# A change to a kernel

A Trainium2 kernel in raw Bass. Each change is traced through the code before it is run; then its result is given, and at the end why.

## The inputs

From the reference program:

~~~python
kernel_name = 'mk_gnn_resnorm_d1_gnn_r8_84e603'
_drawn_inputs = setup_inputs
def setup_inputs(seed: int=0):
    np.random.seed(seed)
    _w = jnp.asarray
    def _rec_inputs():
        import jax
        import jax.numpy as jnp
        _gk = jax.random.key(seed)
        x = -0.0003713 + 1 * jax.random.normal(jax.random.fold_in(_gk, 1), (6250, 128), jnp.float32)
        _s = jax.random.randint(jax.random.fold_in(_gk, 2), (50000,), 0, 6250, jnp.int32)
        _d = jax.random.randint(jax.random.fold_in(_gk, 3), (50000,), 0, 6250, jnp.int32)
        _loop = jnp.arange(6250, dtype=jnp.int32)
        src = jnp.concatenate([_s, _d, _loop])
        dst = jnp.concatenate([_d, _s, _loop])
        _o = jnp.argsort(dst, stable=True)
        src = src[_o]
        dst = dst[_o]
        edge_attr_128 = 9.41057e-06 + 1 * jax.random.normal(jax.random.fold_in(_gk, 11), (106250, 128), jnp.float32)
        return (x, src, dst, edge_attr_128)
    x, src, dst, edge_attr_128 = _rec_inputs()
    def _L0_gnn_setup():
        import jax, jax.numpy as jnp
        import numpy as np
        HIDDEN = 128
        HEADS = 8
        HEAD_DIM = HIDDEN // HEADS
        N_NODES = 12500
        N_EDGES = 200000
        key = jax.random.key(seed)
        ks = jax.random.split(key, 12)
        s = 1.0 / np.sqrt(HIDDEN)
        inp = {'x': jax.random.normal(ks[0], (N_NODES, HIDDEN), dtype=jnp.float32), 'edge_index': jax.random.randint(ks[1], (2, N_EDGES), 0, N_NODES, dtype=jnp.int32), 'edge_emb': jax.random.normal(ks[2], (N_EDGES, HIDDEN), dtype=jnp.float32), 'q_w': jax.random.uniform(ks[3], (HIDDEN, HIDDEN), jnp.float32, -s, s), 'q_b': jax.random.uniform(ks[4], (HIDDEN,), jnp.float32, -s, s), 'k_w': jax.random.uniform(ks[5], (HIDDEN, HIDDEN), jnp.float32, -s, s), 'k_b': jax.random.uniform(ks[6], (HIDDEN,), jnp.float32, -s, s), 'v_w': jax.random.uniform(ks[7], (HIDDEN, HIDDEN), jnp.float32, -s, s), 'v_b': jax.random.uniform(ks[8], (HIDDEN,), jnp.float32, -s, s), 'out_w': jax.random.uniform(ks[9], (HIDDEN, HIDDEN), jnp.float32, -s, s), 'out_b': jax.random.uniform(ks[10], (HIDDEN,), jnp.float32, -s, s), 'eb_w': jax.random.uniform(ks[11], (HEADS, HIDDEN), jnp.float32, -s, s), 'eb_b': jnp.zeros((HEADS,), dtype=jnp.float32)}
        return inp
    _L0_gnn_all = _L0_gnn_setup()
    _L0_gnn_in = {k: v for k, v in _L0_gnn_all.items() if k in ('q_w', 'q_b', 'k_w', 'k_b', 'v_w', 'v_b', 'out_w', 'out_b', 'eb_w', 'eb_b')}
    del _L0_gnn_all
    return {'x': x, 'src': src, 'dst': dst, 'edge_attr_128': edge_attr_128, 'L0_gnn_q_w': _L0_gnn_in['q_w'], 'L0_gnn_q_b': _L0_gnn_in['q_b'], 'L0_gnn_k_w': _L0_gnn_in['k_w'], 'L0_gnn_k_b': _L0_gnn_in['k_b'], 'L0_gnn_v_w': _L0_gnn_in['v_w'], 'L0_gnn_v_b': _L0_gnn_in['v_b'], 'L0_gnn_out_w': _L0_gnn_in['out_w'], 'L0_gnn_out_b': _L0_gnn_in['out_b'], 'L0_gnn_eb_w': _L0_gnn_in['eb_w'], 'L0_gnn_eb_b': _L0_gnn_in['eb_b']}
def setup_inputs(seed=0):
    import zlib
    import numpy as np
    out = dict(_drawn_inputs(seed))
    spreads = {'L0_gnn_eb_b': (0.0, 0.8)}
    factors = {'L0_gnn_q_b': 8.0, 'L0_gnn_k_b': 8.0}
    for name, (base, spread) in spreads.items():
        noise = np.random.default_rng([zlib.crc32(name.encode()), seed]).standard_normal(out[name].shape)
        drawn = base * np.exp(spread * noise) if base else spread * noise
        out[name] = jnp.asarray(drawn.astype(out[name].dtype))
    for name, factor in factors.items():
        out[name] = (out[name] * factor).astype(out[name].dtype)
    return out
~~~

## The kernel

This version passes the check below. Parts that the changes do not touch are left out, as marked.

~~~python
from contextlib import ExitStack
import concourse.bass as bass
import concourse.mybir as mybir
P = 128
F32, BF16, I32 = mybir.dt.float32, mybir.dt.bfloat16, mybir.dt.int32
ALU = mybir.AluOpType
ACT = mybir.ActivationFunctionType
AX = mybir.AxisListType
ds = bass.ds
N, D = 6250, 128
E = 106250
H = 8
DH = D // H
EPS = 1e-5
BN = P - 1
B = -(-N // BN)
BC = B + 2
G = 8
EC = E // P
REST = E - EC * P
SI = -(-(EC + 1) // (2 * G)) * 2
CI = SI * G
T = -(-((E + B * (P - 1)) // P) // (2 * G)) * (2 * G)
ST = T // G
ROWS = T * P + G * P
RW = 16
W = H + D
MT = -(-T // P)
MW = H + W
TRASH = B * P + P
BIG = 1.0e30
GH = G * H
FB = 5
assert B % (2 * FB) == 0 and 2 * P * (CI - EC) < ROWS - T * P and SI * G >= EC + 1
def bcast(ap, dim, count):
    shape = list(ap.shape)
    return ap.unsqueeze(dim).broadcast_to(shape[:dim] + [count] + shape[dim:])
def build(nc, x, src, dst, edge, q_w, q_b, k_w, k_b, v_w, v_b, out_w, out_b, eb_w, eb_b, out):
    kv_dram = nc.dram_tensor("kv_rows", [N, 2 * D], F32, kind="Internal").ap()
    rec_dram = nc.dram_tensor("sorted_records", [ROWS, RW], I32, kind="Internal").ap()
    piece_dram = nc.dram_tensor("pieces", [T, W], F32, kind="Internal").ap()
    ends_dram = nc.dram_tensor("segment_ends", [H, T, 4], F32, kind="Internal").ap()
    merge_dram = nc.dram_tensor("merge_rows", [TRASH + MT * P, MW], F32, kind="Internal").ap()
    with ExitStack() as keep:
        sb = lambda name, shape, dt: keep.enter_context(nc.sbuf_tensor(name, shape, dt))
        c = {
# ... lines 47 to 55 left out
            "carrier": keep.enter_context(nc.semaphore("carrier")),
# ... lines 57 to 59 left out
        with ExitStack() as queries:
            q3 = queries.enter_context(nc.sbuf_tensor("q3", [P, B, 3, D], BF16))
            with ExitStack() as ranks:
                rsb = lambda name, shape, dt: ranks.enter_context(nc.sbuf_tensor(name, shape, dt))
# ... lines 64 to 77 left out
def allocators(nc, ctx, stage):
    return (lambda name, shape, dt: ctx.enter_context(nc.sbuf_tensor(f"{stage}_{name}", shape, dt)),
            lambda name, shape, dt: ctx.enter_context(nc.psum_tensor(f"{stage}_{name}", shape, dt)),
            lambda name: ctx.enter_context(nc.semaphore(f"{stage}_{name}")))
# ... lines 82 to 142 left out
        def _(pe):
            pe.wait_ge(w_in, 16 * 10)
            pe.wait_ge(const_done, 7)
            for k in range(4):
                pe.transpose(w_ps[:, k, :], w_raw[:, k, :], c["ident"][:])
            pe.transpose(w_ps[:, 4, 0:H], w_raw[0:H, 4, :], c["ident"][0:H, 0:H]).then_inc(w_turned, 1)
# ... lines 149 to 151 left out
            def then(ins):
                n[0] += 1
                ins.then_inc(split, 1)
                dve.wait_ge(split, n[0])
# ... lines 156 to 202 left out
        def _(sp):
            sp.dma_start(w_rows[:], out_w).then_inc(wo_in, 16)
        @block.vector
        def _(dve):
            dve.wait_ge(wo_in, 16)
            dve.tensor_copy(w_perm[:].rearrange("p (d h) -> p d h", h=H),
                            w_rows[:].rearrange("p (h d) -> p d h", h=H)).then_inc(wo_perm, 1)
            dve.wait_ge(bias_spread, 1)
            dve.tensor_copy(c["b_rows"][:], bias_ps[:])
            dve.wait_ge(wo_turned, 1)
            dve.tensor_copy(c["w_out"][:], wo_ps[:])
        @block.tensor
        def _(pe):
            pe.matmul(bias_ps[:, 0:3 * D], c["ones"][0:1, :], c["b_kvq"][:], start=True, stop=True)
            pe.matmul(bias_ps[:, 3 * D:], c["ones"][0:1, :], c["b_out"][:], start=True, stop=True).then_inc(bias_spread, 1)
            pe.wait_ge(wo_perm, 1)
            pe.transpose(wo_ps[:], w_perm[:], c["ident"][:]).then_inc(wo_turned, 1)
def bucket_rows(dram, k, tail):
    whole = FB - 1 if tail else FB
    by_row = dram[ds(k * (FB * BN), whole * BN), :].rearrange("(j p) d -> p j d", p=BN)
    parts = [(slice(1, 65), by_row[0:64], slice(0, whole)), (slice(65, P), by_row[64:BN], slice(0, whole))]
    if tail:
        at = (B - 1) * BN
        parts.append((slice(1, 1 + N - at), dram[at:N, :].rearrange("(j p) d -> p j d", j=1), slice(FB - 1, FB)))
    return parts
def in_pairs(eng, step, steps, head=1):
    for k in range(head):
        step(k, 0)
        step(k, 1)
    with eng.Fori(head, steps // 2 - 1) as k:
        step(k, 0)
        step(k, 1)
    step(steps // 2 - 1, 0)
    step(steps // 2 - 1, 1)
def one_hots(dve, c, r, hot_lo, hot_hi, s, hot_ready):
    at = ds(s * G, G)
    dve.tensor_tensor(hot_lo, c["iota_g"][:], bcast(r["lo"][:, at], 1, P), ALU.is_equal)
    dve.tensor_tensor(hot_hi, c["iota_g"][:, 0:BC, :], bcast(r["hi"][:, at], 1, BC), ALU.is_equal).then_inc(hot_ready, 1)
def prepare(nc, c, r, q3, cnt, x, kv_dram, rec_dram, merge_dram):
    S = B // FB
    CS = SI // S
# ... lines 244 to 250 left out
    with ExitStack() as ctx:
# ... lines 252 to 275 left out
        def _(sp):
            sp.wait_ge(x_zeroed, 1)
            def step(k, u):
                if not first(k):
                    sp.wait_ge(x_turned, 2 * k + u - 1)
                for p, rows, j in bucket_rows(x, 2 * k + u, end(k, u)):
                    sp.dma_start(x_rows[p, u, j, :], rows).then_inc(x_in[u], 16)
            in_pairs(sp, step, S)
        @block.gpsimd
        def _(pool):
# ... lines 286 to 299 left out
            def step(k, u):
# ... lines 301 to 305 left out
                if not start(k, u):
                    pool.wait_ge(q_part2, s)
                pool.sem_inc(c["carrier"], 1)
                pool.tensor_tensor(q_left[:], q_out[:, u], part(0), ALU.subtract).then_inc(q_rest, 1)
                pool.wait_ge(q_rest, s + 1)
                pool.tensor_copy(part(1), q_left[:]).then_inc(q_part1, 1)
                pool.wait_ge(q_part1, s + 1)
                pool.sem_inc(c["carrier"], 1)
                pool.tensor_tensor(part(2), q_left[:], part(1), ALU.subtract).then_inc(q_part2, 1)
            in_pairs(pool, step, S)
# ... lines 316 to 318 left out
        def _(pe):
            def count_step(i, u):
                pe.wait_ge(hot_ready, i + 1)
                for t in range(G):
                    mm = pe.matmul(cnt_ps[:, 0:BC], hot_lo[:, u, :, t], hot_hi[:, u, :, t], start=False, stop=False)
                mm.then_inc(hot_used, 1)
            def step(k, u):
# ... lines 326 to 335 left out
                for i, part in enumerate(parts):
                    for w in range(2):
                        count_step(s * CS + 2 * i + w, w)
                    for what, j in part:
# ... lines 340 to 349 left out
                        if j == FB - 1:
                            mm.then_inc(ready, 1)
            pe.sem_inc(hot_used, 1)
            pe.wait_ge(zeroed, 1)
            pe.matmul(cnt_ps[:, 0:BC], zerob[:], zerob[:, 0:BC], start=True, stop=False)
# ... lines 355 to 360 left out
            def store(k, u):
                act.wait_ge(kv_added, 2 * k + u + 1)
                for p, rows, j in bucket_rows(kv_dram, 2 * k + u, end(k, u)):
                    act.dma_start(rows, kv_out[p, u, j, :]).then_inc(kv_stored[u], 16)
            def step(k, u):
                s = 2 * k + u
                act.wait_ge(x_turned, s + 1)
                if not start(k, u):
                    act.wait_ge(kv_ready, s)
                act.copy(x_t[:], turn_ps[:, 0:FB, :]).then_inc(x_kept, 1)
                if not start(k, u):
                    store(k - 1 if u == 0 else k, 1 - u)
# ... lines 373 to 378 left out
            def hots(i, w, new):
                if not new:
                    dve.wait_ge(hot_used, i)
                one_hots(dve, c, r, hot_lo[:, w], hot_hi[:, w], i, hot_ready)
            def add_q_bias(k, u):
                s = 2 * k + u
                dve.wait_ge(q_ready, s + 1)
                if not first(k):
                    dve.wait_ge(q_part1, s - 1)
                dve.tensor_tensor(q_out[:, u], q_ps[:, 0:FB, :], bcast(c["b_rows"][:, 2 * D:3 * D], 1, FB), ALU.add).then_inc(q_added, 1)
            def add_kv_bias(k, u):
                s = 2 * k + u
                dve.wait_ge(kv_ready, s + 1)
                if not first(k):
                    dve.wait_ge(kv_stored[u], k * 32)
                dve.tensor_tensor(kv_out[:, u], kv_ps[:, 0:FB, :], bcast(c["b_rows"][:, 0:2 * D], 1, FB), ALU.add).then_inc(kv_added, 1)
# ... lines 395 to 407 left out
            def hot_pair(s, i):
                for w in range(2):
                    hots(s * CS + 2 * i + w, w, False)
# ... lines 411 to 417 left out
def tables(nc, c, r, cnt):
    with ExitStack() as ctx:
# ... lines 420 to 435 left out
        def _(pool):
            pool.memset(onesb[:], 1.0).then_inc(aux, 1)
            pool.iota(first[:, B:BC], [[P * (CI - EC), BC - B]], base=T * P, channel_multiplier=CI - EC,
                      allow_small_or_imprecise_dtypes=True).then_inc(aux, 1)
            pool.iota(iota_t[:], [[1, T]], base=0, channel_multiplier=0,
                      allow_small_or_imprecise_dtypes=True).then_inc(aux, 1)
        @block.vector
        def _(dve):
            n = [0]
            def then(ins):
                n[0] += 1
                ins.then_inc(done, 1)
                dve.wait_ge(done, n[0])
# ... lines 449 to 453 left out
            then(dve.tensor_tensor_scan(last[:], onesb[:], tiles[:], 0.0, ALU.mult, ALU.add))
            dve.sem_inc(last_known, 1)
            then(dve.tensor_tensor(tiles[:], last[:], tiles[:], ALU.subtract))
            then(dve.scalar_tensor_tensor(first[:, 0:B], tiles[:], float(P), tot_ps[:, 256:256 + B], ALU.mult, ALU.add))
            then(dve.tensor_copy(r["start_a"][:], first[:]))
            then(dve.tensor_tensor(r["start_r"][:], first[:], r["start_a"][:], ALU.subtract))
            dve.wait_ge(summed, 2)
            then(dve.tensor_copy(lastc[0:B, :], turn_ps[0:B, 0:1]))
            then(dve.tensor_scalar(ended[0:B, :], iota_t[0:B, :], lastc[0:B, 0:1], None, ALU.is_ge))
            dve.sem_inc(step_done, 1)
            dve.wait_ge(summed, 3)
            then(dve.tensor_scalar(c["bucket_of"][:].rearrange("a (k t) -> a k t", k=2), bkt_ps[0:1, :, 0:half],
                                   float(B - 1), None, ALU.min))
        @block.tensor
        def _(pe):
            pe.matmul(tot_ps[:, 0:BC], c["ones"][:], cnt[:], start=True, stop=True)
            pe.matmul(tot_ps[:, 256:256 + BC], c["belowf"][:], cnt[:], start=True, stop=True).then_inc(summed, 1)
            pe.wait_ge(last_known, 1)
            pe.transpose(turn_ps[0:B, 0:P], last[:], c["ident"][:]).then_inc(summed, 1)
            pe.wait_ge(step_done, 1)
            for k in range(2):
                mm = pe.matmul(bkt_ps[0:1, k, 0:half], c["ones"][0:B, 0:1], ended[0:B, k * half:(k + 1) * half],
                               start=True, stop=True)
            mm.then_inc(summed, 1)
def rank(nc, c, r, edge, rec_dram):
    with ExitStack() as ctx:
        sb, psum, sem = allocators(nc, ctx, "rank")
        edges = sb("edges", [P, 2, G, D], F32)
        edges_t = sb("edges_t", [P, 2, G // 2, P], F32)
        hot_lo = sb("hot_lo", [P, 2, P, G], BF16)
        hot_hi = sb("hot_hi", [P, 2, BC, G], BF16)
        hot_lo_t = sb("hot_lo_t", [P, 2, G, P], BF16)
        before = sb("before", [P, 2, G, P], BF16)
        next_a = sb("next_a", [P, 2, G + 1, BC], BF16)
        next_r = sb("next_r", [P, 2, G + 1, BC], BF16)
        bias_t = sb("bias_t", [GH, P], F32)
        picked = sb("picked", [P, G, BC], F32)
        slotf = sb("slotf", [P, G], F32)
        slot = sb("slot", [P, G], I32)
        within = sb("within", [P, G], I32)
        tile8 = sb("tile8", [P, G], I32)
        group = sb("group", [P, G], I32)
        row = sb("row", [P, 2, G], I32)
        record = sb("record", [P, 2, G, RW], I32)
        turn_ps = psum("turn_ps", [P, G, P], BF16)
        edge_ps = psum("edge_ps", [P, 2, 4, P], F32)
        next_ps = psum("next_ps", [P, 512], F32)
        same_ps = psum("same_ps", [P, 2, 4, P], F32)
        slot_ps = psum("slot_ps", [P, 512], F32)
        bias_ps = psum("bias_ps", [P, 512], F32)
        edges_in = [sem(f"edges_in{u}") for u in range(2)]
        scattered = [sem(f"scattered{u}") for u in range(2)]
        bias_t_kept, bias_turned = sem("bias_t_kept"), sem("bias_turned")
        edges_turned, edges_kept, bias_ready, bias_kept = map(sem, ("edges_turned", "edges_kept", "bias_ready", "bias_kept"))
        hot_ready, lo_turned, lo_kept, same_ready, before_ready = map(
            sem, ("hot_ready", "lo_turned", "lo_kept", "same_ready", "before_ready"))
        next_ready, next_a_kept, next_r_kept, slots_ready = map(
            sem, ("next_ready", "next_a_kept", "next_r_kept", "slots_ready"))
        picked_ready, slotf_ready, slot_ready, bits_ready, joined, rows_ready, meta_kept, table_ready = map(
            sem, ("picked_ready", "slotf_ready", "slot_ready", "bits_ready", "joined", "rows_ready", "meta_kept", "table_ready"))
        block = ctx.enter_context(nc.Block())
        LAST = SI - 1
        tail = EC - LAST * G
        assert 0 < tail < G
        first = lambda k: isinstance(k, int) and k == 0
        end = lambda k, u: isinstance(k, int) and k == SI // 2 - 1 and u == 1
        @block.sync
        def _(sp):
            by_col = edge[0:EC * P, :].rearrange("(p j) d -> p j d", p=P)
            def step(k, u):
                if not first(k):
                    sp.wait_ge(edges_turned, 2 * (2 * (k - 1) + u) + 2)
                if end(k, u):
                    sp.dma_start(edges[:, u, 0:tail, :], by_col[:, LAST * G:EC, :]).then_inc(edges_in[u], 16)
                    sp.dma_start(edges[0:REST, u, tail, :], edge[EC * P:E, :]).then_inc(edges_in[u], 16)
                else:
                    sp.dma_start(edges[:, u, :, :], by_col[:, ds((2 * k + u) * G, G), :]).then_inc(edges_in[u], 16)
            in_pairs(sp, step, SI)
        @block.gpsimd
        def _(pool):
            def step(k, u):
                s = 2 * k + u
                pool.wait_ge(rows_ready, s + 1)
                pool.wait_ge(meta_kept, s + 1)
                pool.wait_ge(bias_kept, s + 1)
                pool.sem_inc(c["carrier"], 1)
                for t in range(G):
                    pool.indirect_dma_start(rec_dram[:, :], bass.IndirectOffsetOnAxis(ap=row[:, u, t:t + 1], axis=0),
                                            record[:, u, t, :], None).then_inc(scattered[u], 16)
            in_pairs(pool, step, SI)
            for u in range(2):
                pool.wait_ge(scattered[u], 16 * G * (SI // 2))
        @block.tensor
        def _(pe):
            def turn_lo(s, u):
                pe.wait_ge(hot_ready, s + 1)
                if not (isinstance(s, int) and s == 0):
                    pe.wait_ge(lo_kept, s)
                for t in range(G):
                    mm = pe.transpose(turn_ps[:, t, :], hot_lo[:, u, :, t], c["identb"][:])
                mm.then_inc(lo_turned, 1)
            def step(k, u):
                s = 2 * k + u
                if first(k) and u == 0:
                    pe.wait_ge(table_ready, 2)
                else:
                    pe.wait_ge(next_r_kept, s)
                base = lambda part: bcast(part[:, 1 - u, G, :], 1, G + 1)
                table = next_ps[:, 0:(G + 1) * BC].rearrange("p (t b) -> p t b", t=G + 1)
                pe.matmul(table, c["identb"][:], base(next_a), start=True, stop=False)
                pe.matmul(table, c["identb"][:], base(next_r), start=False, stop=False)
                for t in range(G):
                    mm = pe.matmul(table[:, t + 1:, :], hot_lo[:, u, :, t], bcast(hot_hi[:, u, :, t], 1, G - t),
                                   start=False, stop=(t == G - 1))
                mm.then_inc(next_ready, 1)
                pe.wait_ge(lo_kept, s + 1)
                for q in range(2):
                    if not (first(k) and u == 0):
                        pe.wait_ge(before_ready, 2 * s - 1 + q)
                    for t in range(4):
                        mm = pe.matmul(same_ps[:, q, t, :], hot_lo_t[:, u, 4 * q + t, :], hot_lo_t[:, u, 4 * q + t, :],
                                       start=True, stop=True)
                    mm.then_inc(same_ready, 1)
                pe.wait_ge(edges_in[u], 16 * (k + 1) + (16 if end(k, u) else 0))
                for q in range(2):
                    if not (first(k) and u == 0):
                        pe.wait_ge(edges_kept, 2 * s - 1 + q)
                    for t in range(4):
                        mm = pe.transpose(edge_ps[:, q, t, :], edges[:, u, 4 * q + t, :], c["ident"][:])
                    mm.then_inc(edges_turned, 1)
                if not end(k, u):
                    turn_lo(s + 1, 1 - u)
                if not (first(k) and u == 0):
                    pe.wait_ge(bias_kept, s)
                pe.sem_inc(c["carrier"], 1)
                o = bias_ps[0:GH, 0:P]
                pe.matmul(o, c["b_eb"][:], c["ones"][0:1, :], start=True, stop=False)
                for t in range(G):
                    if t % 4 == 0:
                        pe.wait_ge(edges_kept, 2 * s + t // 4 + 1)
                        pe.sem_inc(c["carrier"], 1)
                    mm = pe.matmul(o, c["w_eb"][:, t, :], edges_t[:, t // 4, t % 4, :], start=False, stop=(t == G - 1))
                mm.then_inc(bias_ready, 1)
                pe.wait_ge(next_r_kept, s + 1)
                if not (first(k) and u == 0):
                    pe.wait_ge(picked_ready, s)
                for t in range(G):
                    if t % 4 == 0:
                        pe.wait_ge(before_ready, 2 * s + t // 4 + 1)
                    o = slot_ps[:, t * BC:(t + 1) * BC]
                    pe.matmul(o, hot_lo_t[:, u, t, :], next_a[:, u, t, :], start=True, stop=False)
                    pe.matmul(o, hot_lo_t[:, u, t, :], next_r[:, u, t, :], start=False, stop=False)
                    mm = pe.matmul(o, before[:, u, t, :], hot_hi[:, u, :, t], start=False, stop=True)
                mm.then_inc(slots_ready, 1)
                pe.wait_ge(bias_t_kept, s + 1)
                pe.sem_inc(c["carrier"], 1)
                pe.transpose(bias_ps[:, 192:192 + GH], bias_t[:], c["ident"][0:GH, 0:GH]).then_inc(bias_turned, 1)
            turn_lo(0, 0)
            in_pairs(pe, step, SI)
        @block.scalar
        def _(act):
            def keep_lo(s, u):
                act.wait_ge(lo_turned, s + 1)
                act.copy(hot_lo_t[:, u], turn_ps[:]).then_inc(lo_kept, 1)
            def step(k, u):
                s = 2 * k + u
                act.wait_ge(next_ready, s + 1)
                if not first(k):
                    act.wait_ge(slots_ready, s - 1)
                act.copy(next_a[:, u].rearrange("p t b -> p (t b)"), next_ps[:, 0:(G + 1) * BC]).then_inc(next_a_kept, 1)
                for q in range(2):
                    act.wait_ge(edges_turned, 2 * s + q + 1)
                    if not (first(k) and u == 0):
# ... lines 627 to 637 left out
                if not first(k):
                    act.wait_ge(scattered[u], 16 * G * k)
                act.copy(record[:, u, :, 0:H].bitcast(F32), bias_ps[:, 192:192 + GH].rearrange("p (t h) -> p t h", t=G)
                         ).then_inc(bias_kept, 1)
# ... lines 642 to 645 left out
        def _(dve):
            def front(k, u):
                s = 2 * k + u
                for q in range(2):
                    dve.wait_ge(same_ready, 2 * s + q + 1)
                    dve.tensor_tensor(before[:, u, 4 * q:4 * q + 4, :], same_ps[:, q], bcast(c["below"][:], 1, 4),
                                      ALU.mult).then_inc(before_ready, 1)
                dve.wait_ge(next_a_kept, s + 1)
                dve.tensor_tensor(next_r[:, u].rearrange("p t b -> p (t b)"), next_ps[:, 0:(G + 1) * BC],
                                  next_a[:, u].rearrange("p t b -> p (t b)"), ALU.subtract).then_inc(next_r_kept, 1)
            def back(k, s, u, hots):
# ... lines 657 to 661 left out
                if not (isinstance(k, int) and k == 0):
                    dve.wait_ge(scattered[u], 16 * G * k)
                dve.tensor_copy(record[:, u, :, H:H + 3], r["meta"][:, ds(s * G, G), :]).then_inc(meta_kept, 1)
                dve.wait_ge(slotf_ready, s + 1)
# ... lines 666 to 677 left out
            def step(k, u):
                s = 2 * k + u
                if not (first(k) and u == 0):
                    back(k - 1 if u == 0 else k, s - 1, 1 - u, not end(k, u))
                front(k, u)
# ... lines 683 to 689 left out
def buckets(nc, c, engine, s, lo, hi):
    _, values = nc.values_load_multi_w_load_instructions(
        c["bucket_of"][0:1, ds(s * G + lo, hi - lo)], engines=[engine], min_val=0, max_val=B - 1,
        skip_runtime_bounds_check_because="count() bounds them by a min with B - 1")
    return values
def in_fours(eng, step, steps):
    whole = (steps - 4) // 4
    for k in range(2):
        for v in range(4):
            step(k, v)
    with eng.Fori(2, whole) as k:
        for v in range(4):
            step(k, v)
    for s in range(4 * whole, steps):
        step(s // 4, s % 4)
def attend(nc, c, q3, acc, kv_dram, rec_dram, piece_dram, ends_dram):
# ... lines 706 to 710 left out
    last = lambda k, v: fixed(k) and 4 * k + v == ST - 1
    used = lambda k, v: 2 * k + v // 2
    banks = [range(0, 3), range(3, 6), range(6, G)]
    NB = len(banks)
    with ExitStack() as ctx:
        sb, psum, sem = allocators(nc, ctx, "attend")
        rec = sb("rec", [P, 4, G, RW], I32)
        kv = sb("kv", [P, 4, G, 2 * D], F32)
        keyf = sb("keyf", [P, 2, G, H], F32)
        row_b = sb("row_b", [P, 2, G], BF16)
        key_t = sb("key_t", [GH, 2, P], F32)
        reset = sb("reset", [GH, 2, P + 1], F32)
        begun = sb("begun", [GH, 1], F32)
        carried = sb("carried", [GH, P], F32)
        keep = sb("keep", [P, G], F32)
        row_k = sb("row_k", [P, G], BF16)
        off2 = sb("off2", [P, 2, 4, P], BF16)
        hot_t = sb("hot_t", [P, 2, G, P], BF16)
        hot_b = sb("hot_b", [P, P, G], BF16)
        hot = sb("hot", [P, 2, G, P], F32)
        prod = sb("prod", [P, 2, 4, D], F32)
        score = sb("score", [P, 2, G, H], F32)
        run_max = sb("run_max", [GH, P], F32)
        seg_max = sb("seg_max", [GH, 2, P], F32)
        wv = sb("wv", [P, 2, G, W], F32)
        piece = sb("piece", [1, 2, G, W], F32)
        ends = sb("ends", [GH, 2, 4], F32)
        neg_row = sb("neg_row", [P, 1], F32)
        key_ps = psum("key_ps", [P, 512], F32)
        seg_ps = psum("seg_ps", [P, 512], F32)
        lo_ps = psum("lo_ps", [P, 4, P], F32)
        q_ps = psum("q_ps", [P, 2, 4, P], F32)
        sum_ps = psum("sum_ps", [P, NB, 512], F32)
        rec_in = [sem(f"rec_in{v}") for v in range(4)]
        kv_in = [sem(f"kv_in{v}") for v in range(4)]
        ends_out = [sem(f"ends_out{u}") for u in range(2)]
        pieces_out = [sem(f"pieces_out{u}") for u in range(2)]
        cleared, keys_ready, keys_turned, keys_kept, same_ready, reset_ready, shifted, begun_ready = map(
            sem, ("cleared", "keys_ready", "keys_turned", "keys_kept", "same_ready", "reset_ready", "shifted", "begun_ready"))
        carried_ready, carried_turned, keep_ready, row_ready, hot_b_ready, hot_ready, lo_turned, squared, hot_t_ready = map(
            sem, ("carried_ready", "carried_turned", "keep_ready", "row_ready", "hot_b_ready", "hot_ready", "lo_turned",
                  "squared", "hot_t_ready"))
        q_ready, prod_ready, dot_ready, score_ready, scores_turned, run_ready, max_ready, max_turned, rel_ready = map(
            sem, ("q_ready", "prod_ready", "dot_ready", "score_ready", "scores_turned", "run_ready", "max_ready", "max_turned", "rel_ready"))
        exp_ready, weighted, sums_ready, summed, piece_kept, ends_kept = map(
            sem, ("exp_ready", "weighted", "sums_ready", "summed", "piece_kept", "ends_kept"))
        block = ctx.enter_context(nc.Block())
        @block.sync
        def _(sp):
            def load(k, v):
                sp.dma_start(rec[:, v], rec_dram[ds((4 * k + v) * (G * P), G * P), :].rearrange("(p t) w -> p t w", t=G)
                             ).then_inc(rec_in[v], 16)
            def store_pieces(k, v):
                s, u = 4 * k + v, v % 2
                sp.wait_ge(piece_kept, NB * (s + 1))
                sp.dma_start(piece_dram[ds(s * G, G), :].rearrange("(a t) w -> a t w", a=1), piece[:, u]
                             ).then_inc(pieces_out[u], 16)
            def step(k, v):
                s, u = 4 * k + v, v % 2
                if not (fixed(k) and s + 4 >= ST):
                    sp.wait_ge(score_ready, s + 1)
                    sp.sem_inc(c["carrier"], 1)
                    sp.wait_ge(kv_in[v], 16 * G * (k + 1))
                    sp.sem_inc(c["carrier"], 1)
                    load(k + 1, v)
                sp.wait_ge(ends_kept, s + 1)
                sp.dma_start(ends_dram[:, ds(s * G, G), :].rearrange("h t w -> t h w"), ends[:, u, :]).then_inc(ends_out[u], 16)
                if not start(k, v):
                    store_pieces(*behind(k, v))
            for v in range(4):
                load(0, v)
            in_fours(sp, step, ST)
            store_pieces((ST - 1) // 4, (ST - 1) % 4)
            for u in range(2):
                sp.wait_ge(pieces_out[u], 16 * (ST // 2))
                sp.wait_ge(ends_out[u], 16 * (ST // 2))
        @block.gpsimd
        def _(pool):
            def step(k, v):
                s = 4 * k + v
                if not (fixed(k) and k == 0):
                    pool.wait_ge(weighted, s - 3)
                pool.wait_ge(rec_in[v], 16 * (k + 1))
                pool.sem_inc(c["carrier"], 1)
                for t in range(G):
                    pool.indirect_dma_start(kv[:, v, t, :], None, kv_dram[:, :],
                                            bass.IndirectOffsetOnAxis(ap=rec[:, v, t, H + 2:H + 3], axis=0)
                                            ).then_inc(kv_in[v], 16)
            in_fours(pool, step, ST)
        @block.tensor
        def _(pe):
            def turn_keys(k, v):
                s, u = 4 * k + v, v % 2
                pe.wait_ge(keys_ready, s + 1)
                if not start(k, v):
                    pe.wait_ge(keep_ready, s)
                pe.sem_inc(c["carrier"], 1)
                pe.transpose(key_ps[0:GH, 0:P], keyf[:, u].rearrange("p t h -> p (t h)"), c["ident"][:]).then_inc(keys_turned, 1)
                spread_rows(k, v, 0)
            def shift_keys(k, v):
                s, u = 4 * k + v, v % 2
                pe.wait_ge(keys_kept, s + 1)
                pe.sem_inc(c["carrier"], 1)
                pe.matmul(key_ps[0:GH, P:P + 1], c["shift"][:], key_t[:, u, P - 1:P], start=True, stop=False)
                pe.matmul(key_ps[0:GH, P:P + 1], c["wrap"][:], key_t[:, 1 - u, P - 1:P], start=False, stop=True).then_inc(shifted, 1)
            def spread_rows(k, v, q):
                s, u = 4 * k + v, v % 2
                if not (start(k, v) and q == 0):
                    pe.wait_ge(squared, 2 * s + q)
                for t in range(4):
                    mm = pe.matmul(lo_ps[:, t, :], row_b[:, u, 4 * q + t:4 * q + t + 1].broadcast_to([P, P]),
                                   c["identb"][:], start=True, stop=True)
                mm.then_inc(lo_turned, 1)
            def turn_carried(k, v):
                pe.wait_ge(carried_ready, 4 * k + v + 1)
                pe.sem_inc(c["carrier"], 1)
                pe.transpose(key_ps[:, 192:192 + GH], carried[:], c["ident"][0:GH, 0:GH]).then_inc(carried_turned, 1)
            def sums(k, v, bank):
                s, u = 4 * k + v, v % 2
                if bank == 0:
                    pe.wait_ge(hot_ready, s + 1)
                    if not start(k, v):
                        pe.wait_ge(piece_kept, NB * s)
                    pe.wait_ge(weighted, s + 1)
                for i, t in enumerate(banks[bank]):
                    mm = pe.matmul(sum_ps[:, bank, i * W:(i + 1) * W], hot[:, u, t, :], wv[:, u, t, :], start=True, stop=True)
                mm.then_inc(sums_ready, 1)
            def q_rows(k, v, bucket, q):
                s, u = 4 * k + v, v % 2
                pe.wait_ge(hot_t_ready, 2 * s + q + 1)
                if not start(k, v):
                    pe.wait_ge(prod_ready, 2 * s - 1 + q)
                for t in range(4):
                    for part in range(3):
                        mm = pe.matmul(q_ps[:, q, t, :], hot_t[:, u, 4 * q + t, :], q3[:, ds(bucket[4 * q + t], 1), part, :],
                                       start=(part == 0), stop=(part == 2))
                mm.then_inc(q_ready, 1)
            def step(k, v):
                s, u = 4 * k + v, v % 2
                if not last(k, v):
                    spread_rows(*ahead(k, v), 1)
                    turn_carried(*ahead(k, v))
                if not start(k, v):
                    sums(*behind(k, v), 0)
                    sums(*behind(k, v), 1)
                if not last(k, v):
                    bucket = buckets(nc, c, mybir.EngineType.PE, s + 1, 0, G)
                pe.wait_ge(score_ready, s + 1)
                if not start(k, v):
                    pe.wait_ge(rel_ready, s)
                pe.sem_inc(c["carrier"], 1)
                pe.transpose(seg_ps[0:GH, 0:P], score[:, u].rearrange("p t h -> p (t h)"), c["ident"][:]).then_inc(scores_turned, 1)
                if not start(k, v):
                    sums(*behind(k, v), 2)
                if not last(k, v):
                    q_rows(*ahead(k, v), bucket, 0)
                pe.wait_ge(max_ready, s + 1)
                pe.sem_inc(c["carrier"], 1)
                pe.transpose(seg_ps[:, 192:192 + GH], seg_max[:, u, :], c["ident"][0:GH, 0:GH]).then_inc(max_turned, 1)
                if not (last(k, v) or last(*ahead(k, v))):
                    turn_keys(*ahead(*ahead(k, v)))
                    shift_keys(*ahead(*ahead(k, v)))
                if not last(k, v):
                    q_rows(*ahead(k, v), bucket, 1)
            pe.wait_ge(cleared, 1)
            turn_keys(0, 0)
            shift_keys(0, 0)
            spread_rows(0, 0, 1)
            turn_carried(0, 0)
            turn_keys(0, 1)
            shift_keys(0, 1)
# ... lines 882 to 889 left out
            def keys(k, v):
                s, u = 4 * k + v, v % 2
                act.wait_ge(rec_in[v], 16 * (k + 1))
                if not early(k, v):
                    act.wait_ge(lo_turned, 2 * s - 2)
                act.copy(keyf[:, u], rec[:, v, :, H:H + 1].broadcast_to([P, G, H]))
                act.copy(row_b[:, u], rec[:, v, :, H + 1]).then_inc(keys_ready, 1)
            def keep_keys(k, v):
                act.wait_ge(keys_turned, 4 * k + v + 1)
                if not early(k, v):
                    act.wait_ge(ends_kept, 4 * k + v - 1)
                act.copy(key_t[:, v % 2, :], key_ps[0:GH, 0:P]).then_inc(keys_kept, 1)
            def one_hot_t(k, v):
                s, u = 4 * k + v, v % 2
                for q in range(2):
                    act.wait_ge(lo_turned, 2 * s + q + 1)
                    if not start(k, v):
                        act.wait_ge(hot_t_ready, 2 * s - 1 + q)
                    act.activation(off2[:, q], lo_ps[:], ACT.Square, bias=neg_row[:, 0:1]).then_inc(squared, 1)
                for q in range(2):
                    act.wait_ge(squared, 2 * s + q + 1)
                    if not early(k, v):
                        act.wait_ge(q_ready, 2 * s - 3 + q)
                    act.activation(hot_t[:, u, 4 * q:4 * q + 4, :], off2[:, q], ACT.Relu, bias=1.0, scale=-1.0).then_inc(hot_t_ready, 1)
            def widen_hot(k, v):
                s, u = 4 * k + v, v % 2
                act.wait_ge(hot_b_ready, s + 1)
                if not early(k, v):
                    act.wait_ge(sums_ready, NB * (s - 1))
                act.copy(hot[:, u], hot_b[:].rearrange("p n t -> p t n")).then_inc(hot_ready, 1)
            def pieces(k, v, b):
                s, u, tiles = 4 * k + v, v % 2, banks[b]
                if b == 0 and not early(k, v):
                    act.wait_ge(pieces_out[u], 16 * used(k, v))
                act.wait_ge(summed, G * s + tiles[-1] + 1)
                act.copy(piece[:, u, tiles[0]:tiles[-1] + 1, :],
                         sum_ps[0:1, b, 0:len(tiles) * W].rearrange("a (t w) -> a t w", w=W)).then_inc(piece_kept, 1)
# ... lines 927 to 960 left out
        def _(dve):
            def weigh(k, v):
                u = v % 2
                dve.wait_ge(exp_ready, 4 * k + v + 1)
                dve.tensor_tensor(wv[:, u, :, H:].rearrange("p t (d h) -> p t d h", h=H),
                                  kv[:, v, :, D:].rearrange("p t (d h) -> p t d h", h=H),
                                  bcast(wv[:, u, :, 0:H], 2, DH), ALU.mult).then_inc(weighted, 1)
            def add(bucket, k, v, t):
                s, b, i = 4 * k + v, t // 3, t % 3
                if i == 0:
                    dve.wait_ge(sums_ready, NB * s + b + 1)
                if not (start(k, v) and t < 2):
                    dve.wait_ge(summed, G * s + t - 1)
                a = acc[:, t % 2, ds(bucket[t], 1), :].rearrange("p b w -> p (b w)")
                dve.tensor_tensor(a, sum_ps[:, b, i * W:(i + 1) * W], a, ALU.add).then_inc(summed, 1)
            def segments(k, v):
                s, u = 4 * k + v, v % 2
                dve.wait_ge(keys_kept, s + 1)
                dve.tensor_tensor(reset[:, u, 1:P], key_t[:, u, 1:P], key_t[:, u, 0:P - 1], ALU.is_equal).then_inc(same_ready, 1)
                dve.wait_ge(shifted, s + 1)
                dve.tensor_tensor(begun[:], key_ps[0:GH, P:P + 1], key_t[:, u, 0:1], ALU.is_equal).then_inc(begun_ready, 1)
                dve.wait_ge(same_ready, s + 1)
                dve.tensor_scalar(reset[:, u, 1:P], reset[:, u, 1:P], 1.0, BIG, ALU.subtract, ALU.mult).then_inc(reset_ready, 1)
                dve.wait_ge(begun_ready, s + 1)
                dve.tensor_scalar(carried[:], key_t[:, u, :], key_t[:, u, 0:1], begun[:, 0:1], ALU.is_equal, ALU.mult
                                  ).then_inc(carried_ready, 1)
            def keep_rows(k, v):
                dve.wait_ge(carried_turned, 4 * k + v + 1)
                dve.tensor_scalar(keep[:], key_ps[:, 192:192 + GH:H], -1.0, 1.0, ALU.mult, ALU.add).then_inc(keep_ready, 1)
            def clear_carried(k, v):
                dve.wait_ge(keep_ready, 4 * k + v + 1)
                dve.tensor_tensor(row_k[:], rec[:, v, :, H + 1], keep[:], ALU.mult).then_inc(row_ready, 1)
            def one_hot(k, v):
                s = 4 * k + v
                dve.wait_ge(row_ready, s + 1)
                if not start(k, v):
                    dve.wait_ge(hot_ready, s)
                dve.tensor_tensor(hot_b[:], c["iota_g"][:], bcast(row_k[:], 1, P), ALU.is_equal).then_inc(hot_b_ready, 1)
            def step(k, v):
# ... lines 1000 to 1006 left out
                if not (fixed(k) and 4 * k + v == 0):
                    bucket = buckets(nc, c, mybir.EngineType.DVE, s - 1, 0, 4)
                dve.wait_ge(kv_in[v], 16 * G * (k + 1))
                for q in range(2):
                    dve.wait_ge(q_ready, 2 * s + q + 1)
# ... lines 1012 to 1062 left out
def merge(nc, c, acc, x, x_rows, piece_dram, ends_dram, merge_dram):
    TP = MT * P
    with ExitStack() as ctx:
# ... lines 1066 to 1091 left out
        flags_placed, top_ready, parts_turned, runs_ready = map(sem, ("flags_placed", "top_ready", "parts_turned", "runs_ready"))
        ends_in, piece_in, cleared, done, exp_ready, rows_ready, cols_ready, part_ready, total_ready, total_kept, scattered = map(
            sem, ("ends_in", "piece_in", "cleared", "done", "exp_ready", "rows_ready", "cols_ready",
                  "part_ready", "total_ready", "total_kept", "scattered"))
        rel_ready, x_in, x_cleared, spread, goes_on_ready = map(sem, ("rel_ready", "x_in", "x_cleared", "spread", "goes_on_ready"))
        block = ctx.enter_context(nc.Block())
# ... lines 1098 to 1114 left out
        def _(pool):
# ... lines 1116 to 1127 left out
            for j in range(MT):
                pool.indirect_dma_start(merge_dram[:, :], bass.IndirectOffsetOnAxis(ap=index[:, j:j + 1], axis=0),
                                        total[:, j, :], None).then_inc(scattered, 16)
            pool.wait_ge(scattered, 16 * MT)
        @block.scalar
        def _(act):
            act.wait_ge(ends_in, 16)
            act.copy(top[:].rearrange("h (t e) -> h t e", e=2), ends[:, :, 0:2]).then_inc(top_ready, 1)
            act.wait_ge(spread, 1)
            act.copy(goes_on[:], goes_on_ps[:, 0:TP]).then_inc(goes_on_ready, 1)
            act.wait_ge(rel_ready, 1)
            act.activation(scale[:], scale[:], ACT.Exp).then_inc(exp_ready, 1)
# ... lines 1140 to 1164 left out
        def _(dve):
            n = [0]
            def then(ins):
                n[0] += 1
                ins.then_inc(done, 1)
                dve.wait_ge(done, n[0])
# ... lines 1171 to 1174 left out
            if rest:
                dve.memset(rows[:, 0:2, T:], 0.0)
                dve.memset(rows[:, 3, T:], 0.0)
                then(dve.memset(piece[:, full:MT, :], 0.0))
            dve.sem_inc(cleared, 1)
            dve.wait_ge(ends_in, 16)
            first, last = ends[:, :, 2], ends[:, :, 3]
            dve.tensor_tensor(carry[:, 1:T], ends[:, 1:T, 2], ends[:, 0:T - 1, 3], ALU.is_equal)
            dve.tensor_tensor(rows[:, 3, 1:T], ends[:, 1:T, 2], ends[:, 0:T - 1, 2], ALU.is_equal)
            then(dve.tensor_tensor(whole[:], first, last, ALU.is_equal))
            dve.sem_inc(flags_placed, 1)
            dve.tensor_scalar(reset[:, 0:2 * T:2], carry[:, 0:T], 1.0, BIG, ALU.subtract, ALU.mult)
            dve.tensor_scalar(reset[:, 1:2 * T:2], whole[:], 1.0, BIG, ALU.subtract, ALU.mult)
# ... lines 1188 to 1205 left out
            then(dve.tensor_tensor(rows[:, 1, 1:T], rows[:, 1, 1:T], carry[:, 1:T], ALU.mult))
            dve.sem_inc(rows_ready, 1)
            dve.wait_ge(cols_ready, 1)
            then(dve.tensor_copy(cols[:].rearrange("p m j h -> p (m j h)"), col_ps[:, 0:3 * MT * H]))
# ... lines 1210 to 1223 left out
def finish(nc, c, acc, x_rows, merge_dram, out):
    S = B // FB
# ... lines 1226 to 1232 left out
    with ExitStack() as ctx:
# ... lines 1234 to 1261 left out
        def _(sp):
            rows = lambda b, n: bass.AP(merge_dram.tensor, b * BN * MW, [[MW, P], [BN * MW, n], [1, MW]])
            sp.dma_start(add[:, 0:head, :], rows(0, head)).then_inc(add_in[0], 16)
            sp.dma_start(add[:, head:B, :], rows(head, B - head)).then_inc(add_in[1], 16)
        @block.gpsimd
        def _(pool):
            def step(k, u):
                s = 2 * k + u
                at = ds(s * FB, FB)
                if not early(k, u):
                    pool.wait_ge(mixed_ready, s - 1)
                    pool.sem_inc(c["carrier"], 1)
                pool.tensor_tensor(by_head(both[:, u]), by_head(acc[:, 0, at, :]), bcast(factor[:, at, :], 2, W // H), ALU.mult
                                   ).then_inc(scaled, 1)
                pool.wait_ge(scaled, s + 1)
                pool.sem_inc(c["carrier"], 1)
                pool.tensor_tensor(both[:, u], both[:, u], add[:, at, H:], ALU.add).then_inc(both_ready, 1)
            for i, (b0, b1) in enumerate(((0, head), (head, B))):
# ... lines 1280 to 1306 left out
        def _(act):
            def turn(k, u):
                s = 2 * k + u
                act.wait_ge(turned, s + 1)
                if not start(k, u):
                    act.wait_ge(projected, s)
                act.copy(mixed_t[:], turn_ps[:, 0:FB, :]).then_inc(turn_kept, 1)
            def norm(k, u):
                act.wait_ge(offset_ready, 2 * k + u + 1)
                if not early(k, u):
                    act.wait_ge(y_out[u], 32 * k)
                    act.sem_inc(c["carrier"], 1)
                for j in range(FB):
                    ins = act.activation(y[:, u, j, :], res[:, u, j, :], ACT.Identity, bias=offset[:, j:j + 1], scale=scale[:, j:j + 1])
                ins.then_inc(y_ready, 1)
            def store(k, u):
                act.wait_ge(y_ready, 2 * k + u + 1)
                for p, rows, j in bucket_rows(out, 2 * k + u, end(k, u)):
                    act.dma_start(rows, y[p, u, j, :]).then_inc(y_out[u], 16)
            def step(k, u):
                s = 2 * k + u
                if not start(k, u):
                    norm(*behind(k, u))
                if not end(k, u):
                    turn(*ahead(k, u))
                if not start(k, u):
                    store(*behind(k, u))
                act.wait_ge(moments_ready, FB * (s + 1))
                if not start(k, u):
                    act.wait_ge(scale_ready, s)
                act.activation(dev[:], moments[:, u, :, 1], ACT.Sqrt, bias=eps[:, 0:1]).then_inc(dev_ready, 1)
# ... lines 1338 to 1345 left out
        def _(dve):
            def shares(k, u):
                dve.wait_ge(both_ready, 2 * k + u + 1)
                if not start(k, u):
                    dve.wait_ge(mixed_ready, 2 * k + u)
                dve.tensor_scalar(share[:], both[:, u, :, 0:H], 1e-10, None, ALU.add).then_inc(share_ready, 1)
            def inverse(k, u):
                dve.wait_ge(share_ready, 2 * k + u + 1)
                dve.reciprocal(share[:], share[:]).then_inc(inverse_ready, 1)
            def mix(k, u):
                s = 2 * k + u
                dve.wait_ge(inverse_ready, s + 1)
                if not start(k, u):
                    dve.wait_ge(turned, s)
                dve.tensor_tensor(by_head(mixed[:]), by_head(both[:, u, :, H:]), bcast(share[:], 2, DH), ALU.mult
                                  ).then_inc(mixed_ready, 1)
            def rescale(k, u):
                dve.wait_ge(dev_ready, 2 * k + u + 1)
                if not start(k, u):
                    dve.wait_ge(y_ready, 2 * k + u)
                dve.reciprocal(scale[:], dev[:]).then_inc(scale_ready, 1)
            def offsets(k, u):
                dve.wait_ge(scale_ready, 2 * k + u + 1)
                dve.scalar_tensor_tensor(offset[:], moments[:, u, :, 0], -1.0, scale[:], ALU.mult, ALU.mult).then_inc(offset_ready, 1)
            def step(k, u):
# ... lines 1371 to 1387 left out
                if not start(k, u):
                    dve.wait_ge(moments_ready, FB * s)
                    dve.sem_inc(c["carrier"], 1)
                for j in range(FB):
                    dve.bn_stats(stats[:, j, :], res[:, u, j, :]).then_inc(stats_ready, 1)
                dve.wait_ge(stats_ready, FB * s + FB)
                dve.sem_inc(c["carrier"], 1)
                for j in range(FB):
                    dve.bn_aggr(moments[:, u, j, :], stats[:, j, :]).then_inc(moments_ready, 1)
# ... lines 1397 to 1403 left out
_INS = ["x", "src", "dst", "edge_attr_128"] + [f"L0_gnn_{m}_{p}" for m in ("q", "k", "v", "out", "eb") for p in "wb"]
def kernel(**inputs):
    import numpy as np
    import concourse.bacc as bacc
    from concourse.bass_utils import run_bass_kernel_spmd
    nc = bacc.Bacc("TRN2", target_bir_lowering=False, num_devices=1)
    arrays = {f"in_{name}": np.ascontiguousarray(inputs[name]) for name in _INS}
    args = [nc.dram_tensor(name, a.shape, mybir.dt.from_np(a.dtype), kind="ExternalInput").ap() for name, a in arrays.items()]
    out = nc.dram_tensor("out", (N, D), F32, kind="ExternalOutput").ap()
    build(nc, *args, out)
    return run_bass_kernel_spmd(nc, [arrays], core_ids=[0]).results[0]["out"]
~~~

## The check

Each version is built for the chip and then run in the instruction-level simulator with its race detector on. The run must end, and the outputs must be finite and agree with the reference within bounds. A version can fail by a data race, a semaphore race, a deadlock, NaN or inf, wrong values, a read of memory that it has not written, or a refusal by the build. The simulator fills memory that was never written with NaN and refuses most reads of bytes that still belong to an earlier tile.

## Change 1, to the kernel above

~~~diff
--- before.py
+++ after.py
@@ -538,6 +538,9 @@
                 pool.wait_ge(bias_kept, s + 1)
                 pool.sem_inc(c["carrier"], 1)
                 for t in range(G):
+                    if t == G // 2:
+                        pool.wait_ge(scattered[u], 16 * G * k + 16 * t)
+                        pool.sem_inc(c["carrier"], 1)
                     pool.indirect_dma_start(rec_dram[:, :], bass.IndirectOffsetOnAxis(ap=row[:, u, t:t + 1], axis=0),
                                             record[:, u, t, :], None).then_inc(scattered[u], 16)
             in_pairs(pool, step, SI)
@@ -793,6 +796,9 @@
                 pool.wait_ge(rec_in[v], 16 * (k + 1))
                 pool.sem_inc(c["carrier"], 1)
                 for t in range(G):
+                    if t == G // 2:
+                        pool.wait_ge(kv_in[v], 16 * G * k + 16 * t)
+                        pool.sem_inc(c["carrier"], 1)
                     pool.indirect_dma_start(kv[:, v, t, :], None, kv_dram[:, :],
                                             bass.IndirectOffsetOnAxis(ap=rec[:, v, t, H + 2:H + 3], axis=0)
                                             ).then_inc(kv_in[v], 16)
~~~

### Trace

1. The diff, hunk by hunk.
- Hunk 1, `rank`, gpsimd `step`: before scatter `t == 4`, adds `pool.wait_ge(scattered[u], 16 * G * k + 16 * t)` and `pool.sem_inc(c["carrier"], 1)`. Touches `scattered[0]`, `scattered[1]` and `carrier`; no buffer, bank, shape or index.
- Hunk 2, `attend`, gpsimd `step`: before gather `t == 4`, adds `pool.wait_ge(kv_in[v], 16 * G * k + 16 * t)` and the same `sem_inc`. Touches `kv_in[0..3]` and `carrier`.

2. Constants. G = 8, EC = 830, SI = 104, tail = 830 − 824 = 6. T: (106250 + 50·127) // 128 = 879, rounded up to a multiple of 16 gives 880, so ST = 110. Both new waits read 128k + 64.

3. Who increments `scattered[u]`? Only `pool.indirect_dma_start(...).then_inc(scattered[u], 16)`, eight times per step. `in_pairs(pool, step, SI)` visits each u once per k, with k = 0 fixed, k = 1..50 in `Fori`, and k = 51 fixed. After step (k, u) has landed, the count is 128(k+1).

4. Can the new wait be reached?
- k = 0: needs 64; scatters t = 0..3 are issued ahead of it and give 64.
- k = 25: needs 3264; 25 earlier steps give 3200, four scatters give 64.
- k = 51: needs 6592; the final wait is `16 * G * (SI // 2)` = 6656, which is 6592 + 64.

The four scatters depend only on `rows_ready`, `meta_kept` and `bias_kept`, already passed at the top of the step. No other engine has to move for the wait to clear, so no cycle forms.

5. Can different increments meet 128k + 64? The Trainium skill, "DMA: Bandwidth & Descriptors", warns that when two DMAs in flight share a semaphore, a later DMA's early completions can fill a count before an earlier DMA has landed. That needs increments issued beyond the threshold. At this wait, the queue has issued exactly 8k + 4 scatters on `scattered[u]`, worth 128k + 64 in all. Scatters t = 4..7 stand after the wait in the same stream and are not yet issued. The threshold equals the total issued, so it is met only when all of them have landed, in whatever order they complete.

6. Do the existing waits on `scattered[u]` change meaning? `act.wait_ge(scattered[u], 16 * G * k)` precedes the copy that raises `bias_kept`, and `dve.wait_ge(scattered[u], 16 * G * k)` precedes the copy that raises `meta_kept`. Pool waits on both at `s + 1` before issuing step k's scatters, so those waits still see a total of exactly 128k. The counts are untouched; the second half of each step is only issued later.

7. `kv_in[v]`. `in_fours(pool, step, ST)`: whole = 106 // 4 = 26; k = 0, 1 fixed, k = 2..25 in `Fori`, then s = 104..109, that is k = 26 for v = 0..3 and k = 27 for v = 0, 1. Each v is visited once per k, so k earlier steps give 128k.
- (0, 0): needs 64, from gathers t = 0..3.
- (13, 2): needs 1728 = 1664 + 64.
- (27, 1): needs 3520 = 3456 + 64.

The gathers follow `pool.wait_ge(weighted, s - 3)` and `pool.wait_ge(rec_in[v], 16 * (k + 1))`, and need nothing further. Each threshold is again the total issued on that semaphore, and gathers of other slots increment other semaphores.

8. Readers of `kv_in[v]`. `sp.wait_ge(kv_in[v], 16 * G * (k + 1))` comes before `load(k + 1, v)`, which raises `rec_in[v]`, which pool needs before step k + 1's gathers; the overwrite of `rec[:, v]` therefore still follows all eight gathers. `dve.wait_ge(kv_in[v], 16 * G * (k + 1))` guards the reads of `kv[:, v]` with a full step's count. Nothing that either engine does after that wait feeds gathers t = 4..7 of the step it waits for.

9. The added `sem_inc` on `carrier`. Does a wait count it? Every printed use of `c["carrier"]` is a `sem_inc`; no printed line waits on it or clears it. Its neighbours are the new wait before and a DMA issue after, neither of which carries data through it. The addition is 104 + 110 = 214 increments. The Trainium skill does not say what the largest semaphore value is. Lines of back, build, constants, step and tables are left out.

10. Legality. `16 * G * k + 64` with a loop variable k is an affine expression, the form of `16 * (k + 1)`. No memory is added and no byte is newly read.

11. Weighing. The change adds two self-satisfiable waits and removes nothing; no race, cycle or changed value was found. The riskiest new item is the mid-batch wait on a semaphore shared by several DMAs. It is closed by its position ahead of `pool.indirect_dma_start` for t = 4, which makes `16 * G * k + 16 * t` the whole issued count. The version should pass.

Verdict before the run: it passes the check (chance of passing: 93 in 100).

### Result

The version passed the check. It also gave the right result on a Trainium2 chip.

## Why change 1 passed

A near version failed with a semaphore race:

~~~text
SemaphoreRace: Pool (I-1894) waits for semaphore $143 rank_scattered0 >= 16, which can be met by Pool (I-1888) (incremented it to 16) and also by Pool (I-1891) (incremented it to 32): on hardware the wait may pass after either.
~~~

From that version to this one:

~~~diff
--- before.py
+++ after.py
@@ -539,6 +539,7 @@
                 pool.sem_inc(c["carrier"], 1)
                 for t in range(G):
-                    if t > 1:
-                        pool.wait_ge(scattered[u], 16 * G * k + 16 * (t - 1))
+                    if t == G // 2:
+                        pool.wait_ge(scattered[u], 16 * G * k + 16 * t)
+                        pool.sem_inc(c["carrier"], 1)
                     pool.indirect_dma_start(rec_dram[:, :], bass.IndirectOffsetOnAxis(ap=row[:, u, t:t + 1], axis=0),
                                             record[:, u, t, :], None).then_inc(scattered[u], 16)
@@ -796,6 +797,7 @@
                 pool.sem_inc(c["carrier"], 1)
                 for t in range(G):
-                    if t > 1:
-                        pool.wait_ge(kv_in[v], 16 * G * k + 16 * (t - 1))
+                    if t == G // 2:
+                        pool.wait_ge(kv_in[v], 16 * G * k + 16 * t)
+                        pool.sem_inc(c["carrier"], 1)
                     pool.indirect_dma_start(kv[:, v, t, :], None, kv_dram[:, :],
                                             bass.IndirectOffsetOnAxis(ap=rec[:, v, t, H + 2:H + 3], axis=0)
~~~

The riskiest place is the new wait in the middle of a batch of eight DMAs that share one semaphore. The Trainium skill, "DMA: Bandwidth & Descriptors", gives the rule: with several DMAs in flight on one semaphore, a later one's early completions can fill the count before an earlier one has landed, so a partial count does not say which bytes arrived.

`pool.wait_ge(scattered[u], 16 * G * k + 16 * t)` at `t == G // 2` asks for 128k + 64. By then the queue has issued 8k + 4 scatters on that semaphore, worth 128k + 64, and t = 4 to 7 stand behind the wait. The threshold is the whole issued count. The same holds for `kv_in[v]`.

The near version waited for `16 * G * k + 16 * (t - 1)` when `t > 1`. At k = 0, t = 2 it asks for 16 with two scatters issued, worth 32. The message shows this on `rank_scattered0`: the wait `>= 16` (I-1894) can be met by I-1888 or I-1891, scatters 0 and 1, the only two issued on that semaphore before this wait. That wait only throttles issue, and the waits guarding `record` and `kv` count whole steps, so harm on a chip is unlikely (not run).

The trace in hindsight. The forecast was right. Step 5 decided it: the threshold 128k + 64 equals everything issued on `scattered[u]` at that point, and step 7 carried the same count to `kv_in[v]`. Step 9 rested on printed lines only for "no printed line waits on it or clears it", since some uses of `carrier` may be left out, and it left the largest semaphore value open; step 10 assumed the builder accepts the loop expression by its form. The pass and the right result on a Trainium2 chip settle these doubts for this run.

To carry over. When a wait is added inside a batch of DMAs that share one semaphore, count the increments issued on it before the wait and check that the threshold equals that total, or that every increment beyond the threshold is ordered after those it counts. A threshold one DMA short can be met by different completions.
